# A change to a kernel

A Trainium2 kernel in raw Bass. Each change is traced through the code before it is run; then its result is given, and at the end why.

## The inputs

From the reference program:

~~~python
kernel_name = 'mk_adaln_d1_jaxref_r8_d2fa8e'
~~~

The reference program's inputs, by name, type and shape:

~~~text
L0_attn_x: float32 [2, 512, 256]
L0_attn_w_qkv: float32 [256, 768]
L0_attn_w_o: float32 [256, 256]
L0_attn_dw1: float32 [256, 1, 4, 128]
L0_attn_qkw: float32 [1, 4, 128, 4, 16]
L0_attn_dd_w: float32 [256, 1, 64]
L0_ffn_router_w: float32 [256, 8]
L0_ffn_gate_w: float32 [8, 256, 256]
L0_ffn_up_w: float32 [8, 256, 256]
L0_ffn_down_w: float32 [8, 256, 256]
L0_ffn_shared_gate_w: float32 [256, 256]
L0_ffn_shared_up_w: float32 [256, 256]
L0_ffn_shared_down_w: float32 [256, 256]
L0_c: float32 [2, 256]
L0_wmod: float32 [256, 1536]
~~~

## The kernel

This version passes the check below. Parts that the changes do not touch are left out, as marked.

~~~python
import concourse.bass as bass
from concourse import mybir
from contextlib import ExitStack, contextmanager
P = 128
F32 = mybir.dt.float32
BF16 = mybir.dt.bfloat16
ALU = mybir.AluOpType
ACT = mybir.ActivationFunctionType
AX = mybir.AxisListType
MASKED = 1e30
class Done:
    def __init__(self, sem):
        self.sem, self.base, self.n = sem, 0, 0
    def mark(self, ins, by=1):
        ins.then_inc(self.sem, by)
        self.n += by
        return self.base + self.n
    def now(self):
        return self.base + self.n
    def enter(self, var, per):
        saved = (self.base, self.n)
        self.base, self.n = self.base + self.n + var * per, 0
        return saved
    def leave(self, saved, times, per):
# ... lines 25 to 31 stand in the diff
    NT = BT // P
    TI = T // P
    KT = D // P
    C, _, M4 = qkw.shape
    N = M4 // 4
    HD = D // N
    R = 2
# ... lines 39 to 49 stand in the diff
        def sem(name):
            return ctx.enter_context(nc.semaphore(name))
        bank = [ctx.enter_context(nc.psum_tensor(f"bank{i}", [P, 512], F32)) for i in range(8)]
        xs = sb("xs", [P, NT, D])
        mod = sb("mod", [P, B, 6 * D])
        ident = sb("ident", [P, P])
        ident_b = sb("ident_b", [P, P], BF16)
        mask_b = sb("mask_b", [P, P], BF16)
        ones = sb("ones", [P, P])
# ... lines 59 to 61 left out
        rstd = sb("rstd", [P, NT])
# ... lines 63 to 65 left out
        dw1_s = early[:, KT * 3 * D:].rearrange("p (k n) -> p k n", k=KT)
        qkw_s = sb("qkw_s", [P, C, M4])
        ddw_s = sb("ddw_s", [P, KT, 64])
        woT_s = sb("woT_s", [P, KT, D])
        c_s = sb("c_s", [P, KT * B])
# ... lines 71 to 84 stand in the diff
        O = sb("O", [P, TI, D])
        Bp = sb("Bp", [P, TI, N, N])
        Vb = sb("Vb", [P, TI, D])
        QCg = sb("QCg", [P, T])
        KCg = sb("KCg", [P, T])
        Wq2 = sb("Wq2", [P, TI, R, 4])
        Wp1 = sb("Wp1", [P, TI, R, 4])
        Wk2 = sb("Wk2", [P, TI, R, 4])
        DG = sb("DG", [P, 2, TI, R, 2, P])
        VP = sb("VP", [P, 2, TI, 2, D])
        X = sb("X", [P, 4, T])
        Y = sb("Y", [P, 2, T])
        PT = sb("PT", [P, 2, T])
# ... lines 98 to 100 left out
        ou = sb("ou", [P, 2, D])
        c_rows = [Y[:, i // 2, D + P * (i % 2):D + P * (i % 2) + P] for i in range(KT * B)]
        hT = sb("hT", [P, 2, KT, P])
        h = Y[:, :, 0:D]
        late = DG[:, 1, :, :, :, :].rearrange("p a b c d -> p (a b c d)")
        gl = late[:, 0:1024].rearrange("p (a n) -> p a n", a=2)
        gh = late[:, 1024:2048].rearrange("p (a c t) -> p a c t", a=2, c=C)
        wmod_s = [QC[:, :, :].rearrange("p a b -> p (a b)")[:, 0:6 * D],
                  KC[:, :, :].rearrange("p a b -> p (a b)")[:, 0:6 * D]]
        stackv = VP[:, :, :, :, :].rearrange("p a b c d -> p (a b c d)")
# ... lines 111 to 127 stand in the diff
        c_exp, c_ready, mod_mm, mod_copied = (sem(n) for n in ("c_exp", "c_ready", "mod_mm", "mod_copied"))
        var_ready, root_ready = sem("var_ready"), sem("root_ready")
        h_ready, hT_mm, hT_ready = sem("h_ready"), sem("hT_mm"), sem("hT_ready")
        dwh_mm, g_sq, g_arg, g_tanh, g_ready = (sem(n) for n in ("dwh_mm", "g_sq", "g_arg", "g_tanh", "g_ready"))
        proj_mm, proj_copied = sem("proj_mm"), sem("proj_copied")
        stack_ready, stack_mm, stack_act, stack_dve = (sem(n) for n in ("stack_ready", "stack_mm", "stack_act", "stack_dve"))
        hh_mm, hq_copied, hk_copied = sem("hh_mm"), sem("hq_copied"), sem("hk_copied")
        rows_ready, wk2_ready, pair_ready = sem("rows_ready"), sem("wk2_ready"), sem("pair_ready")
        logit_mm, logit_read, prod_ready = sem("logit_mm"), sem("logit_read"), sem("prod_ready")
        exp_done, prob_ready, hp_added = sem("exp_done"), sem("prob_ready"), sem("hp_added")
        pt_mm, pt_ready, pv_mm, o_read = sem("pt_mm"), sem("pt_ready"), sem("pv_mm"), sem("o_read")
# ... lines 139 to 147 stand in the diff
            return (k % 8) // 2, k // 8 % 2, k % 2
        @contextmanager
        def counted(done, loop, times, per):
            with loop as var:
                saved = done.enter(var, per)
                yield var
                done.leave(saved, times, per)
        def run_groups(fori, step, lag):
            for k in range(lag):
                step(0, k, False)
            with fori(0, G - 1) as g:
                for k in range(lag, HEADS + lag):
                    step(g, k, False)
            for k in range(lag, HEADS + lag):
                step(G - 1, k, True)
        def bc(ap, axis, n):
            a = ap.unsqueeze(axis)
            shape = list(a.shape)
            shape[axis] = n
# ... lines 167 to 176 stand in the diff
            sp.dma_start(c_s[:, :].rearrange("p (k b) -> p k b", k=KT),
                         cT.rearrange("(k p) b -> p k b", p=P)).then_inc(d_c, 16)
            for k in range(KT):
                sp.dma_start(wmod_s[k], wmod[P * k:P * (k + 1), :]).then_inc(d_wm, 16)
            sp.dma_start(xs[:, :, :], x.rearrange("(a p) d -> p a d", p=P)).then_inc(d_x, 16)
            sp.dma_start(wqkv_s[:, :, :], w_qkv.rearrange("(k p) n -> p k n", p=P)).then_inc(d_w, 16)
            sp.dma_start(dw1_s[:, :, :], dw1.rearrange("(k p) n -> p k n", p=P)).then_inc(d_w, 16)
            sp.dma_start(qkw_s[:, :, :], qkw.rearrange("c k m -> k c m")).then_inc(d_w, 16)
# ... lines 185 to 201 stand in the diff
            sp.wait_ge(d_out, 16 * NT)
        @block.gpsimd
        def _(pool):
            pool.memset(ident[:, :], 0.0)
            pool.memset(mask_b[:, :], 0.0)
            pool.memset(ident_b[:, :], 0.0).then_inc(pool_done, 1)
            pool.wait_ge(pool_done, 1)
            for m in (ident, ident_b):
                pool.affine_select(out=m[:, :], in_=m[:, :], compare_op=ALU.not_equal, fill=1.0,
# ... lines 211 to 220 stand in the diff
                    pool.wait_ge(stack_act, (b + 1) * 3 * TI)
                    pool.wait_ge(stack_dve, (b + 1) * 2 * TI)
                    for p in range(2):
                        def copy_rows(dst, c, i):
                            src = W[:, bass.ds(b * TI, TI), bass.ds(g * 4 + (c * M4 + i * N + 2 * p), N + 2)]
                            for r in range(R):
                                last = pool.tensor_copy(dst[:, :, r, 2 * p:2 * p + 2], src[:, :, r * N:r * N + 2])
                            return last
                        pool.wait_ge(pair_ready, bg * 2 + p + C_ONE)
# ... lines 230 to 239 left out
                        for s in range(TI):
                            for r in range(R):
                                pool.tensor_tensor(DG[:, p, s, r, :, :], bc(ident[:, :], 1, 2),
                                                   bc(Wk2[:, s, r, 2 * p:2 * p + 2], 2, P), ALU.mult)
                            for j in range(2):
                                m = g * 4 + (2 * p + j)
                                last = pool.tensor_tensor(
                                    VP[:, p, s, j, :].rearrange("p (n h) -> p n h", n=N),
# ... lines 248 to 258 stand in the diff
            for i in range(3 * B):
                act.wait_ge(mod_mm, i + 1)
                act.activation(mod[:, i // 3, 512 * (i % 3):512 * (i % 3) + 512], bank[i][:, :], ACT.Copy).then_inc(mod_copied, 1)
            def root(i, n):
# ... lines 263 to 265 left out
            with act.Fori(0, B) as b:
                for t in range(TI):
# ... lines 268 to 270 left out
                    act.activation(hT[:, p, :, :], bk[0][:, 0:D].rearrange("p (k t) -> p k t", k=KT), ACT.Copy).then_inc(hT_ready, 1)
# ... lines 272 to 282 left out
            with act.Fori(0, B) as b:
# ... lines 284 to 298 left out
                def step(g, k, last):
                    base = (b * G + g) * HEADS
                    def product(k):
                        t, p, j = at(k)
                        if k % 8 == 0:
                            act.wait_ge(pair_ready, (b * G + g) * 2 + (k // 8 + 1 + C_ONE))
                        act.wait_ge(logit_read, base + (k - 1 + C_LOGIT))
                        act.activation(Y[:, k % 2, 0:P * (t + 1)], HQ[:, 0, TRI[t]:TRI[t + 1]], ACT.Copy,
                                       scale=Wq2[:, t, 0, 2 * p + j:2 * p + j + 1]).then_inc(prod_ready, 1)
                    def exponential(k):
                        t, p, j = at(k)
                        xk = X[:, k % 4, 0:P * (t + 1)]
                        act.wait_ge(logit_read, base + (k + 1 + C_LOGIT))
                        act.activation(xk, xk, ACT.Exp, bias=rowmin[:, k % 4:k % 4 + 1], scale=-1.0,
                                       accum_out=rowsum[:, k % 4:k % 4 + 1]).then_inc(exp_done, 1)
                    def transposed(k):
                        t, p, j = at(k)
                        act.wait_ge(pt_mm, base + (k + 1 + C_PT))
                        act.wait_ge(pv_mm, base + (k - 1 + C_PV))
                        act.activation(PT[:, k % 2, 0:P * (t + 1)], bank[4 + k % 2][:, 0:P * (t + 1)], ACT.Copy).then_inc(pt_ready, 1)
                    if k == 0:
                        product(0)
                    if k + 1 < HEADS or not last:
                        product(k + 1)
                    if k < HEADS or not last:
                        exponential(k)
                    if k >= 2 and (k - 2 < HEADS or not last):
                        transposed(k - 2)
                run_groups(act.Fori, step, 2)
                for t in range(TI):
                    for r in range(R):
                        act.wait_ge(hp_mm, b * 8 + (2 * t + r + 1))
                        act.activation(X[:, r, 0:P * (t + 1)], bank[r][:, 0:P * (t + 1)], ACT.Copy).then_inc(hp_ready, 1)
                    act.wait_ge(oT_mm, b * TI + t + 1)
                    act.activation(hT[:, 0, :, :], bank[3][:, 0:D].rearrange("p (k t) -> p k t", k=KT), ACT.Copy).then_inc(oT_ready, 1)
            root(2, NT)
            for t in range(NT):
                act.wait_ge(h2_mm, t + 1)
# ... lines 337 to 362 stand in the diff
            def wait(v):
                dve.wait_ge(dve_done, v)
            dve.sem_inc(logit_read, C_LOGIT)
# ... lines 366 to 371 stand in the diff
            wait(done.mark(dve.tensor_scalar(c_e[:, 1, :], c_e[:, 0, :], 1.0, None, ALU.add)))
            wait(done.mark(dve.reciprocal(c_e[:, 2, :], c_e[:, 1, :])))
            wait(done.mark(dve.tensor_tensor(c_e[:, 0, :], c_e[:, 2, :], c_s[:, :], ALU.mult)))
            for i in range(KT * B):
                ins = dve.tensor_scalar(c_rows[i], ones[:, :], c_e[:, 0, i:i + 1], None, ALU.mult)
            ins.then_inc(c_ready, 1)
            def layernorm_stats():
                for t in range(NT):
                    v = done.mark(dve.bn_stats(stats[:, t, :], xs[:, t, :]))
# ... lines 381 to 384 left out
                dve.tensor_scalar(nw[:, 0, 0:NT], mean_var[:, :, 1], LN_EPS, None, ALU.add).then_inc(var_ready, 1)
# ... lines 386 to 398 left out
            for o in (2, 5):
                gate = mod[:, :, o * D:(o + 1) * D]
                up, low = (sq[:, i * B * D:(i + 1) * B * D].rearrange("p (b d) -> p b d", b=B) for i in range(2))
# ... lines 402 to 406 left out
            def modulated(dst, tile, b, scale, shift):
                wait(done.mark(dve.tensor_scalar(dst, xs[:, tile, :], mean_var[:, tile, 0:1], rstd[:, bass.ds(tile, 1)], ALU.subtract, ALU.mult)))
                wait(done.mark(dve.tensor_tensor(dst, dst, mod[:, b, scale * D:(scale + 1) * D], ALU.mult)))
                return dve.tensor_tensor(dst, dst, mod[:, b, shift * D:(shift + 1) * D], ALU.add)
            PER = 3 * TI
# ... lines 412 to 440 left out
            with dve.Fori(0, B) as b:
# ... lines 442 to 534 left out
                def fori(lo, hi):
                    return counted(done, dve.Fori(lo, hi), hi - lo, PER_G)
                run_groups(fori, step, 6)
                wait(done.now())
                for t in range(TI):
# ... lines 540 to 542 left out
                    for r in range(R):
                        ins = dve.tensor_tensor(ou[:, r, :].rearrange("p (n h) -> p n h", n=N),
                                                bank[2][:, r * D:(r + 1) * D].rearrange("p (n h) -> p n h", n=N),
                                                bc(w[:, 2, 2 + r, :], 2, HD), ALU.mult)
                    wait(done.mark(ins))
                    wait(done.mark(dve.tensor_tensor(O[:, t, :], O[:, t, :], ou[:, 0, :], ALU.add)))
                    dve.tensor_tensor(O[:, t, :], O[:, t, :], ou[:, 1, :], ALU.add).then_inc(o_ready, 1)
                    dve.wait_ge(ao_mm, tile + 1)
                    wait(done.mark(dve.tensor_tensor(ou[:, 0, :], bank[3][:, D:2 * D], mod[:, b, 2 * D:3 * D], ALU.mult)))
                    dve.tensor_tensor(xs[:, tile, :], xs[:, tile, :], ou[:, 0, :], ALU.add).then_inc(x1_ready, 1)
                done.leave(saved_b, B, PER_B)
            dve.wait_ge(x1_ready, NT)
# ... lines 555 to 563 stand in the diff
            dve.tensor_tensor(rone[:, :, :], rl[:, :, :], bc(rbest[:, :], 2, E), ALU.is_equal).then_inc(r_max, 1)
            dve.wait_ge(r_max, 1)
# ... lines 566 to 595 stand in the diff
            pe.sem_inc(pt_mm, C_PT)
            pe.sem_inc(pv_mm, C_PV)
            pe.sem_inc(hmT_mm, C_E)
            pe.sem_inc(dn_mm, C_E)
            pe.wait_ge(c_ready, 1)
            pe.wait_ge(d_wm, 16 * KT)
            for b in range(B):
                for j in range(3):
                    for k in range(KT):
                        mm = pe.matmul(bank[3 * b + j][:, :], c_rows[k * B + b], wmod_s[k][:, 512 * j:512 * j + 512], start=(k == 0), stop=(k == KT - 1))
                    mm.then_inc(mod_mm, 1)
            pe.wait_ge(pool_ready, 1)
            pe.wait_ge(d_w, 16 * 6)
            pe.wait_ge(mod_copied, 3 * B)
            with pe.Fori(0, B) as b:
                for t in range(TI):
# ... lines 612 to 615 left out
                    for k in range(KT):
                        mm = pe.transpose(bk[0][:, k * P:(k + 1) * P], h[:, p, k * P:(k + 1) * P], ident[:, :])
                    mm.then_inc(hT_mm, 1)
                    pe.wait_ge(hT_ready, tile + 1)
                    for c in range(C):
                        for k in range(KT):
                            mm = pe.matmul(bk[2][:, c * P:(c + 1) * P], dw1_s[:, k, c * P:(c + 1) * P], hT[:, p, k, :], start=(k == 0), stop=(k == KT - 1))
# ... lines 623 to 634 left out
            with pe.Fori(0, B) as b:
# ... lines 636 to 667 left out
                def step(g, k, last):
                    base = (b * G + g) * HEADS
                    def logits(k):
                        t, p, j = at(k)
                        row = 32 * (2 * p + j)
                        bk = bank[k % 4]
                        if k % 8 == 0:
                            pe.wait_ge(pair_ready, (b * G + g) * 2 + (k // 8 + 1 + C_ONE))
                        pe.wait_ge(logit_read, base + (k - 3 + C_LOGIT))
                        pe.matmul(bk[:, 0:P * (t + 1)], QCg[row:row + 32, P * t:P * (t + 1)], KCg[row:row + 32, 0:P * (t + 1)],
                                  start=True, stop=False, tile_position=(row, 0))
                        for s in range(t + 1):
                            for r in range(R):
                                off = TRK[s] + P * (t - s)
                                pe.matmul(bk[:, s * P:(s + 1) * P], HK[:, r, off:off + P], DG[:, p, s, r, j, :], start=False, stop=False)
                        pe.matmul(bk[:, t * P:(t + 1) * P], ident_b[:, :], mask_b[:, :], start=False, stop=True).then_inc(logit_mm, 1)
                    def transposes(k):
                        t, p, j = at(k)
                        pe.wait_ge(prob_ready, base + (k + 1))
                        pe.wait_ge(pt_ready, base + (k - 1 + C_E))
                        for s in range(t + 1):
                            mm = pe.transpose(bank[4 + k % 2][:, s * P:(s + 1) * P], X[:, k % 4, s * P:(s + 1) * P], ident[:, :])
                        mm.then_inc(pt_mm, 1)
                    def values(k):
                        t, p, j = at(k)
                        u = k // 2
                        bk = bank[6 + u % 2]
                        if j == 0:
                            pe.wait_ge(o_read, (b * G + g) * 8 + (u - 1 + C_O))
                        pe.wait_ge(pt_ready, base + (k + 1 + C_E))
                        for s in range(t + 1):
                            pe.matmul(bk[:, 0:D], PT[:, k % 2, s * P:(s + 1) * P], VP[:, p, s, j, :],
                                      start=(j == 0 and s == 0), stop=(j == 1 and s == t), skip_group_check=True)
                        for s in range(t + 1):
                            mm = pe.matmul(bk[:, D + j * HD:D + (j + 1) * HD], PT[:, k % 2, s * P:(s + 1) * P], Vb[:, s, bass.ds((g * 4 + (2 * p + j)) * HD, HD)],
                                           start=False, stop=(s == t), skip_group_check=True)
                        mm.then_inc(pv_mm, 1)
                    if k < HEADS or not last:
                        logits(k)
                    if k >= 2 and (k - 2 < HEADS or not last):
                        transposes(k - 2)
                    if k >= 3:
                        values(k - 3)
                run_groups(pe.Fori, step, 3)
                pe.wait_ge(hp_added, (b + 1) * G * HEADS + C_HP)
                for t in range(TI):
# ... lines 714 to 716 left out
                    for r in range(R):
                        for s in range(t + 1):
                            mm = pe.transpose(bank[r][:, s * P:(s + 1) * P], Hp[:, r, TRI[t] + s * P:TRI[t] + (s + 1) * P], ident[:, :])
                        mm.then_inc(hp_mm, 1)
                    pe.wait_ge(hp_ready, b * 8 + (2 * t + 2))
                    for r in range(R):
                        for s in range(t + 1):
                            mm = pe.matmul(bank[2][:, r * D:(r + 1) * D], X[:, r, s * P:(s + 1) * P], Vb[:, s, :], start=(s == 0), stop=(s == t))
                    mm.then_inc(hv_mm, 1)
                    pe.wait_ge(o_ready, tile + 1)
                    for k in range(KT):
                        mm = pe.transpose(bank[3][:, k * P:(k + 1) * P], O[:, t, k * P:(k + 1) * P], ident[:, :])
                    mm.then_inc(oT_mm, 1)
                    pe.wait_ge(oT_ready, tile + 1)
                    for k in range(KT):
                        mm = pe.matmul(bank[3][:, D:2 * D], hT[:, 0, k, :], woT_s[:, k, :], start=(k == 0), stop=(k == KT - 1))
                    mm.then_inc(ao_mm, 1)
            for t in range(NT):
                pe.wait_ge(h2_ready, t + 1)
# ... lines 736 to 742 stand in the diff
                for k in range(KT):
# ... lines 744 to 784 stand in the diff
    import numpy as np
    import concourse.bacc as bacc
    from concourse import mybir as mb
    from concourse.bass_utils import run_bass_kernel_spmd
    x = np.asarray(L0_attn_x)
    b, t, d = x.shape
    laid_out = [
# ... lines 792 to 802 left out
        ("shared_up", np.asarray(L0_ffn_shared_up_w)),
        ("shared_down", np.asarray(L0_ffn_shared_down_w)),
        ("cT", np.asarray(L0_c).T),
        ("wmod", np.asarray(L0_wmod)),
    ]
    nc = bacc.Bacc("TRN2", target_bir_lowering=False, num_devices=1)
    arrays, args = {}, []
    for name, a in laid_out:
# ... lines 811 to 816 stand in the diff
    return r.results[0]["out_x"].reshape(b, t, d)
~~~

## The check

Each version is built for the chip and then run in the instruction-level simulator with its race detector on. The run must end, and the outputs must be finite and agree with the reference within bounds. A version can fail by a data race, a semaphore race, a deadlock, NaN or inf, wrong values, a read of memory that it has not written, or a refusal by the build. The simulator fills memory that was never written with NaN and refuses most reads of bytes that still belong to an earlier tile.

## Change 1, to the kernel above

~~~diff
--- before.py
+++ after.py
@@ -25,7 +25,7 @@
         assert self.n == per, (self.n, per)
         self.base, self.n = saved[0], saved[1] + times * per
 def adaln_layer(nc, x, w_qkv, w_oT, dw1, qkw, dd_w, router_w, gate_w, up_w, down_w,
-                shared_gate, shared_up, shared_down, cT, wmod, out):
+                shared_gate, shared_up, shared_down, cT, wmod, slots_in, slots_out, out):
     BT, D = x.shape
     B = cT.shape[1]
     T = BT // B
@@ -39,11 +39,14 @@
     G = N // 4
     E = router_w.shape[1]
     F = gate_w.shape[2]
+    NSLOT = slots_in.shape[0] // P
+    EW = KT * 2 * F + (F // P) * D
     QSCALE = -float(HD) ** -0.5
     LN_EPS, RMS_EPS = 1e-5, 1e-6
     TRI = [P * (t * (t + 1) // 2) for t in range(TI + 1)]
     TRK = [P * (TI * s - s * (s - 1) // 2) for s in range(TI + 1)]
     assert D == 256 and N == 16 and C == 4 and TI == 4 and F == D and E == 8
+    assert NSLOT * P >= BT + E * (P - 1) and NSLOT % 4 == 0
     with ExitStack() as ctx:
         def sb(name, shape, dt=F32):
             return ctx.enter_context(nc.sbuf_tensor(name, shape, dt))
@@ -71,14 +74,21 @@
         c_e = sb("c_e", [P, 3, KT * B])
         W = sb("W", [P, NT, C * M4])
         DD = sb("DD", [P, NT, 64])
-        QK = sb("QK", [P, NT, 2 * D])
-        V = sb("V", [P, NT, D])
+        big = sb("big", [P, E * EW])
+        cut = [0]
+        def part(*shape):
+            n = shape[0] * shape[1]
+            cut[0] += n
+            return big[:, cut[0] - n:cut[0]].rearrange("p (a b) -> p a b", a=shape[0])
+        V = part(NT, D)
+        QK = part(NT, 2 * D)
+        QT = part(KT, T)
+        KTr = part(KT, T)
+        QW = part(R * KT, T)
+        KW = part(R * KT, T)
+        assert cut[0] <= E * EW
         QC = sb("QC", [P, G, T])
         KC = sb("KC", [P, G, T])
-        QT = sb("QT", [P, KT, T])
-        KTr = sb("KTr", [P, KT, T])
-        QW = sb("QW", [P, R * KT, T])
-        KW = sb("KW", [P, R * KT, T])
         HQ = sb("HQ", [P, R, TRI[TI]])
         HK = sb("HK", [P, R, TRK[TI]])
         Hp = early[:, :].rearrange("p (r n) -> p r n", r=R)
@@ -111,17 +121,36 @@
         stack = [stackv[:, 512 * i:512 * i + 512] for i in range(5)]
         sq = DG[:, 0, :, :, :, :].rearrange("p a b c d -> p (a b c d)")[:, 0:1024]
         bt = DG[:, 1, :, :, :, :].rearrange("p a b c d -> p (a b c d)")[:, 0:512]
-        gu_s = QK[:, :, :].rearrange("p a b -> p (a b)")
-        x2T = QW[:, 0:KT * 2, :].rearrange("p (k a) t -> p k (a t)", k=KT)
+        shared_s = QC[:, :, :].rearrange("p a b -> p (a b)")[:, 0:EW]
+        x2T = late.rearrange("p (k t) -> p k t", k=KT)
+        rows = stackv[:, 0:NT * D].rearrange("p (t d) -> p t d", d=D)
+        back = stackv[:, NT * D:2 * NT * D].rearrange("p (t d) -> p t d", d=D)
+        zeros = stackv[:, 3 * 1024:3 * 1024 + D]
+        RING = 4
+        slot_x = sq.rearrange("p (r d) -> p r d", r=RING)
+        slot_y = Bp[:, :, :, :].rearrange("p s m n -> p s (m n)")
+        slot_xT = O[:, 0:2, :].rearrange("p s (k t) -> p s k t", k=KT)
         rl = sb("rl", [P, NT, E])
         rbest = sb("rbest", [P, NT])
         rone = sb("rone", [P, NT, E])
+        rank = sb("rank", [P, NT, E])
         eio = sb("eio", [P, E])
-        half = sb("half", [P, NT, E + 1])
-        pick = sb("pick", [P, NT, E + 1])
         rw_s = sb("rw_s", [P, KT, E])
+        before = sb("before", [P, P])
+        start_of = sb("start_of", [P, NT])
+        below = sb("below", [P, E, E])
+        slot_no = sb("slot_no", [P, NSLOT])
+        tiles_of = sb("tiles_of", [P, 3, E])
+        ecmp = sb("ecmp", [P, NSLOT * E])
+        slot_e = sb("slot_e", [P, NSLOT])
+        slot_expert = sb("slot_expert", [P, NSLOT], mybir.dt.int32)
+        row_f = sb("row_f", [P, NT])
+        row_of = sb("row_of", [P, NT], mybir.dt.uint32)
         d_x, d_c, d_wm, d_w, d_out = (sem(n) for n in ("d_x", "d_c", "d_wm", "d_w", "d_out"))
-        d_gu = [sem("d_gu0"), sem("d_gu1")]
+        d_zero, d_gu, d_shared, d_scatter = sem("d_zero"), sem("d_gu"), sem("d_shared"), sem("d_scatter")
+        d_slot = [sem(f"d_slot{i}") for i in range(RING)]
+        d_y = [sem(f"d_y{i}") for i in range(RING)]
+        d_back = [sem(f"d_back{i}") for i in range(NT)]
         dve_done, pool_done = sem("dve_done"), sem("pool_done")
         dve_step, pe_step = sem("dve_step"), sem("pe_step")
         pool_ready, ones_ready = sem("pool_ready"), sem("ones_ready")
@@ -139,9 +168,11 @@
         hp_mm, hp_ready, hv_mm = sem("hp_mm"), sem("hp_ready"), sem("hv_mm")
         o_ready, oT_mm, oT_ready, ao_mm, x1_ready = (sem(n) for n in ("o_ready", "oT_mm", "oT_ready", "ao_mm", "x1_ready"))
         h2_ready, h2_mm, h2_T, r_mm, r_max = (sem(n) for n in ("h2_ready", "h2_mm", "h2_T", "r_mm", "r_max"))
-        half_ready, pick_ready = sem("half_ready"), sem("pick_ready")
-        gu_mm, th_ready, hm_ready, hmT_mm, hmT_ready, dn_mm, out_ready = (
-            sem(n) for n in ("gu_mm", "th_ready", "hm_ready", "hmT_mm", "hmT_ready", "dn_mm", "out_ready"))
+        half_ready, one_ready, rank_mm, rows_scaled, route_ready, slot_known = (
+            sem(n) for n in ("half_ready", "one_ready", "rank_mm", "rows_scaled", "route_ready", "slot_known"))
+        xT_mm, xT_ready, y_ready, zeros_ready = sem("xT_mm"), sem("xT_ready"), sem("y_ready"), sem("zeros_ready")
+        gu_mm, th_ready, hm_ready, hmT_mm, hmT_ready, dn_mm, dn_read, out_ready = (
+            sem(n) for n in ("gu_mm", "th_ready", "hm_ready", "hmT_mm", "hmT_ready", "dn_mm", "dn_read", "out_ready"))
         C_LOGIT, C_PT, C_PV, C_EXP, C_HP, C_O, C_ONE, C_E = 4, 4, 16, 16, 16, 2, 1, 2
         HEADS = 16
         def at(k):
@@ -167,10 +198,24 @@
             return a.broadcast_to(shape)
         def weights_of(tile):
             return W[:, bass.ds(tile, 1), :].rearrange("p a (c i n) -> p (a c) i n", c=C, i=4)
-        def expert_slot(slot):
-            base = slot * 6 * D
-            return (gu_s[:, base:base + 4 * D].rearrange("p (k n) -> p k n", k=KT),
-                    gu_s[:, base + 4 * D:base + 6 * D].rearrange("p (k n) -> p k n", k=KT))
+        def expert_weights(base, e=None):
+            if e is None:
+                w = base
+            else:
+                w = base[:, bass.ds(e * EW, EW)]
+            return (w[:, 0:2 * KT * F].rearrange("p (k n) -> p k n", k=KT),
+                    w[:, 2 * KT * F:EW].rearrange("p (k n) -> p k n", k=F // P))
+        LAG = 3
+        def run_experts(fori, step):
+            for j in range(-NT, LAG):
+                step(0, j, False)
+            with fori(0, NSLOT // RING - 1) as i:
+                for j in range(LAG, RING + LAG):
+                    step(i, j, False)
+            for j in range(LAG, RING + LAG):
+                step(NSLOT // RING - 1, j, True)
+        def there(j, last):
+            return j >= -NT and (j < RING or not last)
         block = ctx.enter_context(nc.Block())
         @block.sync
         def _(sp):
@@ -185,17 +230,25 @@
             sp.dma_start(ddw_s[:, :, :], dd_w.rearrange("(k p) n -> p k n", p=P)).then_inc(d_w, 16)
             sp.dma_start(woT_s[:, :, :], w_oT.rearrange("(k p) n -> p k n", p=P)).then_inc(d_w, 16)
             sp.dma_start(rw_s[:, :, :], router_w.rearrange("(k p) n -> p k n", p=P)).then_inc(d_w, 16)
-            def load_expert(slot, gate, up, down):
-                g, d = expert_slot(slot)
-                sp.dma_start(g[:, :, 0:D], gate.rearrange("(k p) n -> p k n", p=P)).then_inc(d_gu[slot], 16)
-                sp.dma_start(g[:, :, D:2 * D], up.rearrange("(k p) n -> p k n", p=P)).then_inc(d_gu[slot], 16)
-                sp.dma_start(d, down.rearrange("(k p) n -> p k n", p=P)).then_inc(d_gu[slot], 16)
-            sp.wait_ge(stack_mm, 5 * NT)
-            load_expert(0, shared_gate, shared_up, shared_down)
-            load_expert(1, gate_w[0], up_w[0], down_w[0])
-            for e in range(1, E):
-                sp.wait_ge(dn_mm, C_E + NT * e)
-                load_expert((e + 1) % 2, gate_w[e], up_w[e], down_w[e])
+            sp.wait_ge(zeros_ready, 1)
+            sp.dma_start(slots_in.rearrange("(a p) d -> p a d", p=P), bc(zeros, 1, NSLOT)).then_inc(d_zero, 16)
+            def load_expert(base, gate, up, down, landed):
+                g, d = expert_weights(base)
+                sp.dma_start(g[:, :, 0:F], gate.rearrange("(k p) n -> p k n", p=P)).then_inc(landed, 16)
+                sp.dma_start(g[:, :, F:2 * F], up.rearrange("(k p) n -> p k n", p=P)).then_inc(landed, 16)
+                sp.dma_start(d, down.rearrange("(k p) n -> p k n", p=P)).then_inc(landed, 16)
+            sp.wait_ge(hh_mm, B * 16)
+            sp.wait_ge(hk_copied, B * 8)
+            for e in range(E):
+                load_expert(big[:, e * EW:(e + 1) * EW], gate_w[e], up_w[e], down_w[e], d_gu)
+            sp.wait_ge(pair_ready, B * G * 2 + C_ONE)
+            load_expert(shared_s, shared_gate, shared_up, shared_down, d_shared)
+            for r in range(RING):
+                sp.sem_inc(d_y[r], 16)
+            with sp.Fori(0, NSLOT // RING) as i:
+                for r in range(RING):
+                    sp.wait_ge(y_ready, i * RING + (r + 1))
+                    sp.dma_start(slots_out[bass.ds(i * (RING * P) + r * P, P), :], slot_y[:, r, :]).then_inc(d_y[r], 16)
             for t in range(NT):
                 sp.wait_ge(out_ready, t + 1)
                 sp.dma_start(out[P * t:P * (t + 1), :], xs[:, t, :]).then_inc(d_out, 16)
@@ -211,10 +264,23 @@
                                    base=0, pattern=[[-1, P]], channel_multiplier=1)
             pool.affine_select(out=mask_b[:, :], in_=mask_b[:, :], compare_op=ALU.is_ge, fill=MASKED,
                                base=0, pattern=[[-1, P]], channel_multiplier=1)
+            pool.memset(zeros, 0.0).then_inc(zeros_ready, 1)
+            pool.memset(before[:, :], 1.0)
+            pool.memset(below[:, :, :], 1.0).then_inc(pool_done, 1)
+            pool.wait_ge(pool_done, 2)
+            pool.affine_select(out=before[:, :], in_=before[:, :], compare_op=ALU.is_ge, fill=0.0,
+                               base=-1, pattern=[[1, P]], channel_multiplier=-1)
+            pool.affine_select(out=below[:, :, :], in_=below[:, :, :], compare_op=ALU.is_ge, fill=0.0,
+                               base=-1, pattern=[[1, E], [-1, E]], channel_multiplier=0)
+            pool.iota(start_of[:, :], pattern=[[P, NT]], base=0, channel_multiplier=0,
+                      allow_small_or_imprecise_dtypes=True)
+            pool.iota(slot_no[:, :], pattern=[[1, NSLOT]], base=0, channel_multiplier=0,
+                      allow_small_or_imprecise_dtypes=True)
             pool.iota(eio[:, :], pattern=[[1, E]], base=0, channel_multiplier=0,
                       allow_small_or_imprecise_dtypes=True).then_inc(pool_ready, 1)
             pool.wait_ge(pool_ready, 1)
             pool.sem_inc(pair_ready, C_ONE)
+            pool.wait_ge(d_zero, 16)
             with pool.Fori(0, B) as b:
                 with pool.Fori(0, G) as g:
                     bg = b * G + g
@@ -248,11 +314,29 @@
                                     Vb[:, s, :].rearrange("p (n h) -> p n h", n=N),
                                     bc(Bp[:, s, bass.ds(m, 1), :].rearrange("p a n -> p (a n)"), 2, HD), ALU.mult)
                         last.then_inc(pair_ready, 1)
+            pool.wait_ge(route_ready, 1)
+            for t in range(NT):
+                pool.wait_ge(rows_scaled, t + 1)
+                pool.indirect_dma_start(out=slots_in[:, :], out_offset=bass.IndirectOffsetOnAxis(ap=row_of[:, t:t + 1], axis=0),
+                                        in_=rows[:, t, :], in_offset=None).then_inc(d_scatter, 16)
+            pool.wait_ge(d_scatter, 16 * NT)
+            for r in range(RING):
+                pool.dma_start(slot_x[:, r, :], slots_in[P * r:P * (r + 1), :]).then_inc(d_slot[r], 16)
+            with pool.Fori(0, NSLOT // RING - 1) as i:
+                for r in range(RING):
+                    pool.wait_ge(xT_mm, i * RING + (r + 1))
+                    pool.dma_start(slot_x[:, r, :], slots_in[bass.ds(i * (RING * P) + (RING + r) * P, P), :]).then_inc(d_slot[r], 16)
+            for r in range(RING):
+                pool.wait_ge(d_y[r], 16 * (NSLOT // RING + 1))
+            for t in range(NT):
+                pool.indirect_dma_start(out=back[:, t, :], out_offset=None, in_=slots_out[:, :],
+                                        in_offset=bass.IndirectOffsetOnAxis(ap=row_of[:, t:t + 1], axis=0)).then_inc(d_back[t], 16)
         @block.scalar
         def _(act):
             act.sem_inc(exp_done, C_EXP)
             act.sem_inc(pt_ready, C_E)
             act.sem_inc(hmT_ready, C_E)
+            act.sem_inc(xT_ready, C_E)
             act.sem_inc(proj_copied, C_E)
             act.wait_ge(d_c, 16)
             act.activation(c_e[:, 0, :], c_s[:, :], ACT.Exp, scale=-1.0).then_inc(c_exp, 1)
@@ -337,26 +421,26 @@
                 act.activation(x2T[:, :, P * t:P * (t + 1)], bank[t % 2][:, 0:D].rearrange("p (k t) -> p k t", k=KT), ACT.Copy).then_inc(h2_T, 1)
             act.wait_ge(r_max, 1)
             act.activation(rbest[:, :], rbest[:, :], ACT.Tanh, scale=0.5).then_inc(half_ready, 1)
-            act.wait_ge(pick_ready, 1)
-            def experts(first, count):
-                def tanh(k):
-                    e, t = first + k // NT, k % NT
-                    act.wait_ge(gu_mm, first * NT + (k + 1))
-                    act.wait_ge(hm_ready, first * NT + (k - 1 + C_E))
-                    act.activation(Y[:, t % 2, 0:F], bank[t % 2][:, 0:F], ACT.Tanh, scale=half[:, t, bass.ds(e, 1)]).then_inc(th_ready, 1)
-                def transposed(k):
-                    t = k % NT
-                    act.wait_ge(hmT_mm, first * NT + (k + 1 + C_E))
-                    act.wait_ge(dn_mm, first * NT + (k - 1 + C_E))
-                    act.activation(hT[:, t % 2, :, :], bank[2 + t % 2][:, 0:F].rearrange("p (k t) -> p k t", k=KT), ACT.Copy).then_inc(hmT_ready, 1)
-                for k in range(NT * count + 1):
-                    if k < NT * count:
-                        tanh(k)
-                    if k >= 1:
-                        transposed(k - 1)
-            experts(0, 1)
-            with act.Fori(0, E // 2) as i:
-                experts(i * 2 + 1, 2)
+            def step(i, j, last):
+                def slot_transposed(j):
+                    act.wait_ge(xT_mm, i * RING + (j + 1))
+                    act.wait_ge(gu_mm, i * RING + (NT + j - 1))
+                    act.activation(slot_xT[:, j % 2, :, :], bank[6 + j % 2][:, 0:D].rearrange("p (k t) -> p k t", k=KT), ACT.Copy).then_inc(xT_ready, 1)
+                def tanh(j):
+                    act.wait_ge(gu_mm, i * RING + (NT + j + 1))
+                    act.wait_ge(hm_ready, i * RING + (NT + j - 1 + C_E))
+                    act.activation(Y[:, j % 2, 0:F], bank[j % 2][:, 0:F], ACT.Tanh, scale=0.5).then_inc(th_ready, 1)
+                def hidden_transposed(j):
+                    act.wait_ge(hmT_mm, i * RING + (NT + j + 1 + C_E))
+                    act.wait_ge(dn_mm, i * RING + (NT + j - 1 + C_E))
+                    act.activation(hT[:, j % 2, :, :], bank[2 + j % 2][:, 0:F].rearrange("p (k t) -> p k t", k=KT), ACT.Copy).then_inc(hmT_ready, 1)
+                if j >= 0 and there(j, last):
+                    slot_transposed(j)
+                if there(j - 2, last):
+                    hidden_transposed(j - 2)
+                if there(j - 1, last):
+                    tanh(j - 1)
+            run_experts(act.Fori, step)
         @block.vector
         def _(dve):
             done = Done(dve_done)
@@ -366,6 +450,7 @@
             dve.sem_inc(o_read, C_O)
             dve.sem_inc(hp_added, C_HP)
             dve.sem_inc(hm_ready, C_E)
+            dve.sem_inc(dn_read, C_E)
             dve.memset(ones[:, :], 1.0).then_inc(ones_ready, 1)
             dve.wait_ge(ones_ready, 1)
             dve.wait_ge(c_exp, 1)
@@ -555,9 +640,7 @@
             layernorm_stats()
             rsqrt(2, NT, rstd[:, :])
             for t in range(NT):
-                if t >= 2:
-                    dve.wait_ge(h2_mm, t - 1)
-                modulated(h[:, t % 2, :], t, t // TI, 4, 3).then_inc(h2_ready, 1)
+                modulated(rows[:, t, :], t, t // TI, 4, 3).then_inc(h2_ready, 1)
             dve.wait_ge(r_mm, 1)
             wait(done.mark(dve.tensor_copy(rl[:, :, :], bank[2][:, 0:NT * E].rearrange("p (t e) -> p t e", e=E))))
             wait(done.mark(dve.tensor_reduce(rbest[:, :], rl[:, :, :], AX.X, ALU.max)))
@@ -566,30 +649,65 @@
             wait(done.mark(dve.tensor_scalar(rl[:, :, :], bc(eio[:, :], 1, NT), -float(E), None, ALU.add)))
             wait(done.mark(dve.tensor_tensor(rone[:, :, :], rone[:, :, :], rl[:, :, :], ALU.mult)))
             wait(done.mark(dve.tensor_reduce(rstd[:, :], rone[:, :, :], AX.X, ALU.min)))
-            wait(done.mark(dve.tensor_tensor(rone[:, :, :], rl[:, :, :], bc(rstd[:, :], 2, E), ALU.is_equal)))
+            dve.tensor_tensor(rone[:, :, :], rl[:, :, :], bc(rstd[:, :], 2, E), ALU.is_equal).then_inc(one_ready, 1)
+            dve.wait_ge(one_ready, 1)
             dve.wait_ge(half_ready, 1)
             wait(done.mark(dve.tensor_scalar(rbest[:, :], rbest[:, :], 0.5, 0.5, ALU.mult, ALU.add)))
-            dve.memset(half[:, :, 0:1], 0.5)
-            dve.memset(pick[:, :, 0:1], 0.5)
-            done.mark(dve.tensor_scalar(half[:, :, 1:E + 1], bc(rbest[:, :], 2, E), 0.5, None, ALU.mult))
-            wait(done.mark(dve.tensor_tensor(rone[:, :, :], rone[:, :, :], bc(rbest[:, :], 2, E), ALU.mult)))
-            dve.tensor_tensor(pick[:, :, 1:E + 1], rone[:, :, :], half[:, :, 1:E + 1], ALU.mult).then_inc(pick_ready, 1)
-            dve.wait_ge(pick_ready, 1)
-            def experts(first, count):
-                for k in range(NT * count):
-                    e, t = first + k // NT, k % NT
-                    dve.wait_ge(th_ready, first * NT + (k + 1))
-                    wait(done.mark(dve.scalar_tensor_tensor(Y[:, t % 2, 0:F], Y[:, t % 2, 0:F], 1.0, bank[t % 2][:, 0:F], ALU.add, ALU.mult)))
-                    dve.wait_ge(hmT_mm, first * NT + (k - 1 + C_E))
-                    dve.scalar_tensor_tensor(X[:, t % 2, 0:F], bank[t % 2][:, F:2 * F], pick[:, t, bass.ds(e, 1)], Y[:, t % 2, 0:F], ALU.mult, ALU.mult).then_inc(hm_ready, 1)
-            experts(0, 1)
-            with dve.Fori(0, E // 2) as i:
-                saved = done.enter(i, 2 * NT)
-                experts(i * 2 + 1, 2)
-                done.leave(saved, E // 2, 2 * NT)
-            dve.wait_ge(dn_mm, NT * (E + 1) + C_E)
             for t in range(NT):
-                wait(done.mark(dve.tensor_tensor(ou[:, t % 2, :], bank[4 + t // 2][:, (t % 2) * D:(t % 2 + 1) * D], mod[:, t // TI, 5 * D:6 * D], ALU.mult)))
+                dve.tensor_scalar(rows[:, t, :], rows[:, t, :], rbest[:, t:t + 1], None, ALU.mult).then_inc(rows_scaled, 1)
+            dve.wait_ge(rank_mm, 1)
+            cnt = bank[3][:, NT * E:(NT + 1) * E]
+            need = ecmp[:, 0:NT * E].rearrange("p (e j) -> p e j", j=NT)
+            wait(done.mark(dve.tensor_copy(rank[:, 0, :], cnt)))
+            wait(done.mark(dve.tensor_tensor(need, bc(rank[:, 0, :], 2, NT), bc(start_of[:, :], 1, E), ALU.is_gt)))
+            wait(done.mark(dve.tensor_reduce(tiles_of[:, 0, :], need, AX.X, ALU.add)))
+            prior = ecmp[:, 0:E * E].rearrange("p (e f) -> p e f", f=E)
+            wait(done.mark(dve.tensor_tensor(prior, bc(tiles_of[:, 0, :], 1, E), below[:, :, :], ALU.mult)))
+            wait(done.mark(dve.tensor_reduce(tiles_of[:, 1, :], prior, AX.X, ALU.add)))
+            v = done.mark(dve.tensor_tensor(tiles_of[:, 2, :], tiles_of[:, 0, :], tiles_of[:, 1, :], ALU.add))
+            wait(done.mark(dve.scalar_tensor_tensor(rank[:, :, :], bc(tiles_of[:, 1, :], 1, NT), float(P),
+                                                    bank[3][:, 0:NT * E].rearrange("p (t e) -> p t e", e=E), ALU.mult, ALU.add)))
+            wait(done.mark(dve.tensor_tensor(rank[:, :, :], rank[:, :, :], rone[:, :, :], ALU.mult)))
+            wait(done.mark(dve.tensor_reduce(row_f[:, :], rank[:, :, :], AX.X, ALU.add)))
+            dve.tensor_copy(row_of[:, :], row_f[:, :]).then_inc(route_ready, 1)
+            ended = ecmp[:, :].rearrange("p (s e) -> p s e", e=E)
+            wait(done.mark(dve.tensor_tensor(ended, bc(tiles_of[:, 2, :], 1, NSLOT), bc(slot_no[:, :], 2, E), ALU.is_le)))
+            wait(done.mark(dve.tensor_reduce(slot_e[:, :], ended, AX.X, ALU.add)))
+            dve.tensor_scalar(slot_expert[:, :], slot_e[:, :], float(E - 1), None, ALU.min).then_inc(slot_known, 1)
+            def step(i, j, last):
+                def hidden(j):
+                    p = j % 2
+                    dve.wait_ge(th_ready, i * RING + (NT + j + 1))
+                    wait(done.mark(dve.scalar_tensor_tensor(Y[:, p, 0:F], Y[:, p, 0:F], 1.0, bank[p][:, 0:F], ALU.add, ALU.mult)))
+                    dve.wait_ge(hmT_mm, i * RING + (NT + j - 1 + C_E))
+                    dve.scalar_tensor_tensor(X[:, p, 0:F], bank[p][:, F:2 * F], 0.5, Y[:, p, 0:F], ALU.mult, ALU.mult).then_inc(hm_ready, 1)
+                def output(j):
+                    y = bank[4 + j % 2][:, 0:D]
+                    dve.wait_ge(dn_mm, i * RING + (NT + j + 1 + C_E))
+                    if j < 0:
+                        t = NT + j
+                        dve.tensor_tensor(ou[:, t % 2, :], y, mod[:, t // TI, 5 * D:6 * D], ALU.mult).then_inc(dn_read, 1)
+                        dve.wait_ge(dn_read, t + 1 + C_E)
+                        v = done.mark(dve.tensor_tensor(xs[:, t, :], xs[:, t, :], ou[:, t % 2, :], ALU.add))
+                        wait(v)
+                    else:
+                        r = j % RING
+                        dve.wait_ge(d_y[r], (i + j // RING + 1) * 16)
+                        dve.tensor_copy(slot_y[:, r, :], y).then_inc(dn_read, 1)
+                        dve.wait_ge(dn_read, i * RING + (NT + j + 1 + C_E))
+                        dve.sem_inc(y_ready, 1)
+                if there(j - 1, last):
+                    hidden(j - 1)
+                if there(j - 3, last):
+                    output(j - 3)
+            def fori(lo, hi):
+                return counted(done, dve.Fori(lo, hi), hi - lo, RING)
+            run_experts(fori, step)
+            for t in range(NT):
+                dve.wait_ge(d_back[t], 16)
+                if t >= 2:
+                    dve.wait_ge(out_ready, t - 1)
+                wait(done.mark(dve.tensor_tensor(ou[:, t % 2, :], back[:, t, :], mod[:, t // TI, 5 * D:6 * D], ALU.mult)))
                 dve.tensor_tensor(xs[:, t, :], xs[:, t, :], ou[:, t % 2, :], ALU.add).then_inc(out_ready, 1)
         @block.tensor
         def _(pe):
@@ -736,7 +854,7 @@
                 if t >= 2:
                     pe.wait_ge(h2_T, t - 1)
                 for k in range(KT):
-                    mm = pe.transpose(bank[t % 2][:, k * P:(k + 1) * P], h[:, t % 2, k * P:(k + 1) * P], ident[:, :])
+                    mm = pe.transpose(bank[t % 2][:, k * P:(k + 1) * P], rows[:, t, k * P:(k + 1) * P], ident[:, :])
                 mm.then_inc(h2_mm, 1)
             pe.wait_ge(h2_T, NT)
             for t in range(NT):
@@ -744,41 +862,66 @@
                     mm = pe.matmul(bank[2][:, t * E:(t + 1) * E], x2T[:, k, P * t:P * (t + 1)], rw_s[:, k, :], start=(k == 0), stop=(k == KT - 1))
             mm.then_inc(r_mm, 1)
             pe.wait_ge(r_max, 1)
-            def experts(first, count, slots, landed, fresh):
-                def gate_up(k):
-                    t = k % NT
-                    w, _ = expert_slot(slots[k // NT])
-                    if t == 0:
-                        pe.wait_ge(d_gu[slots[k // NT]], landed[k // NT])
-                    pe.wait_ge(hm_ready, first * NT + (k - 1 + C_E))
+            def routing():
+                flat = rone[:, :, :].rearrange("p t e -> p (t e)")
+                pe.wait_ge(one_ready, 1)
+                pe.matmul(bank[3][:, 0:NT * E], before[:, :], flat, start=True, stop=False, skip_group_check=True)
+                for d in range(1, NT):
+                    pe.matmul(bank[3][:, d * E:NT * E], ones[:, :], flat[:, 0:(NT - d) * E], start=False, stop=(d == NT - 1), skip_group_check=True)
+                for t in range(NT):
+                    mm = pe.matmul(bank[3][:, NT * E:(NT + 1) * E], ones[:, :], flat[:, t * E:(t + 1) * E], start=False, stop=(t == NT - 1), skip_group_check=True)
+                mm.then_inc(rank_mm, 1)
+            def step(i, j, last):
+                def slot_transposes(j):
+                    r = j % RING
+                    if j == 0 and i == 0:
+                        pe.wait_ge(slot_known, 1)
+                        pe.wait_ge(d_gu, 16 * 3 * E)
+                    pe.wait_ge(d_slot[r], (i + j // RING + 1) * 16)
+                    pe.wait_ge(xT_ready, i * RING + (j - 1 + C_E))
+                    for k in range(KT):
+                        mm = pe.transpose(bank[6 + j % 2][:, k * P:(k + 1) * P], slot_x[:, r, k * P:(k + 1) * P], ident[:, :])
+                    mm.then_inc(xT_mm, 1)
+                def expert_of(j):
+                    return pe.value_load(slot_expert[0:1, bass.ds(i * RING + j, 1)], min_val=0, max_val=E - 1)
+                def gate_up(j):
+                    if j == -NT:
+                        pe.wait_ge(d_shared, 16 * 3)
+                    if j < 0:
+                        src, (w, _) = x2T[:, :, P * (NT + j):P * (NT + j + 1)], expert_weights(shared_s)
+                    else:
+                        pe.wait_ge(xT_ready, i * RING + (j + 1 + C_E))
+                        src, (w, _) = slot_xT[:, j % 2, :, :], expert_weights(big, expert_of(j))
+                    pe.wait_ge(hm_ready, i * RING + (NT + j - 1 + C_E))
                     for c in range(KT):
-                        mm = pe.matmul(bank[t % 2][:, :], x2T[:, c, P * t:P * (t + 1)], w[:, c, :], start=(c == 0), stop=(c == KT - 1))
+                        mm = pe.matmul(bank[j % 2][:, :], src[:, c, :], w[:, c, :], start=(c == 0), stop=(c == KT - 1))
                     mm.then_inc(gu_mm, 1)
-                def transposes(k):
-                    t = k % NT
-                    pe.wait_ge(hm_ready, first * NT + (k + 1 + C_E))
-                    pe.wait_ge(hmT_ready, first * NT + (k - 1 + C_E))
+                def hidden_transposes(j):
+                    pe.wait_ge(hm_ready, i * RING + (NT + j + 1 + C_E))
+                    pe.wait_ge(hmT_ready, i * RING + (NT + j - 1 + C_E))
+                    if j == -NT + 1:
+                        pe.wait_ge(route_ready, 1)
                     for c in range(KT):
-                        mm = pe.transpose(bank[2 + t % 2][:, c * P:(c + 1) * P], X[:, t % 2, c * P:(c + 1) * P], ident[:, :])
+                        mm = pe.transpose(bank[2 + j % 2][:, c * P:(c + 1) * P], X[:, j % 2, c * P:(c + 1) * P], ident[:, :])
                     mm.then_inc(hmT_mm, 1)
-                def down(k):
-                    t = k % NT
-                    _, w = expert_slot(slots[k // NT])
-                    pe.wait_ge(hmT_ready, first * NT + (k + 1 + C_E))
-                    for c in range(KT):
-                        mm = pe.matmul(bank[4 + t // 2][:, (t % 2) * D:(t % 2 + 1) * D], hT[:, t % 2, c, :], w[:, c, :],
-                                       start=(fresh and t % 2 == 0 and c == 0), stop=(c == KT - 1), skip_group_check=True)
+                def down(j):
+                    _, w = expert_weights(shared_s) if j < 0 else expert_weights(big, expert_of(j))
+                    pe.wait_ge(hmT_ready, i * RING + (NT + j + 1 + C_E))
+                    pe.wait_ge(dn_read, i * RING + (NT + j - 1 + C_E))
+                    for c in range(F // P):
+                        mm = pe.matmul(bank[4 + j % 2][:, 0:D], hT[:, j % 2, c, :], w[:, c, :], start=(c == 0), stop=(c == KT - 1))
                     mm.then_inc(dn_mm, 1)
-                for k in range(NT * count + 2):
-                    if k < NT * count:
-                        gate_up(k)
-                    if 1 <= k < NT * count + 1:
-                        transposes(k - 1)
-                    if k >= 2:
-                        down(k - 2)
-            experts(0, 1, [0], [48], True)
-            with pe.Fori(0, E // 2) as i:
-                experts(i * 2 + 1, 2, [1, 0], [i * 48 + 48, i * 48 + 96], False)
+                if j >= 0 and there(j, last):
+                    slot_transposes(j)
+                if there(j - 1, last):
+                    gate_up(j - 1)
+                if j == -NT + 1:
+                    routing()
+                if there(j - 2, last):
+                    hidden_transposes(j - 2)
+                if there(j - 3, last):
+                    down(j - 3)
+            run_experts(pe.Fori, step)
 def kernel(L0_attn_x, L0_attn_w_qkv, L0_attn_w_o, L0_attn_dw1, L0_attn_qkw, L0_attn_dd_w, L0_ffn_router_w,
            L0_ffn_gate_w, L0_ffn_up_w, L0_ffn_down_w, L0_ffn_shared_gate_w, L0_ffn_shared_up_w,
            L0_ffn_shared_down_w, L0_c, L0_wmod):
@@ -811,6 +954,9 @@
         a = np.ascontiguousarray(a)
         arrays["in_" + name] = a
         args.append(nc.dram_tensor("in_" + name, a.shape, mb.dt.from_np(a.dtype), kind="ExternalInput").ap())
+    slot_tiles = -(-(b * t + 8 * 127) // 512) * 4
+    for name in ("slots_in", "slots_out"):
+        args.append(nc.dram_tensor(name, (slot_tiles * 128, d), mb.dt.float32, kind="Internal").ap())
     out = nc.dram_tensor("out_x", (b * t, d), mb.dt.float32, kind="ExternalOutput").ap()
     adaln_layer(nc, *args, out)
     r = run_bass_kernel_spmd(nc, [arrays], core_ids=[0])
~~~

### Trace

1. The diff in order.
   - Signature: gains `slots_in`, `slots_out`. NSLOT, EW and an assert are added.
   - SBUF: V, QK, QT, KTr, QW, KW become parts of `big`. `shared_s` lies on QC, x2T on DG half 1, `slot_x` on DG half 0, rows/back/zeros on VP, `slot_y` on Bp, `slot_xT` on O. Small routing tiles and new semaphores are added.
   - sync: zero-fill DMA, all expert loads, shared load, slots_out stores.
   - gpsimd: constants, scatter, ring loads, gather.
   - scalar, vector, tensor: a `step` pipeline under `run_experts`; routing in bank 3; slots through banks 6 and 7.
   - Host: two Internal DRAM tensors.

2. Shapes. B=2, T=512, BT=1024, NT=8, so `slot_tiles` = ceil(2040/512)*4 = 16, and 2048 >= 1024+8*127 holds. EW = 2*512+2*256 = 1536, E*EW = 12288. The parts are 2048+4096+1024+1024+2048+2048 = 12288, so the assert passes exactly. `shared_s` needs 1536 of QC's 2048. x2T needs 2*1024, and DG half 1 has 4*2*2*128 = 2048. rows and back fill VP's 4096; zeros at 3072..3327 is clear of the stacks (0..2559). New small tiles cost about 1.9 KB against 0.6 KB removed. The printed buffers come to roughly 202 KB per partition, about 11 KB below the usable space the Trainium skill gives; the few unseen allocations look small.

3. Is the zero fill ordered? `pool.memset(zeros, 0.0).then_inc(zeros_ready, 1)`, sync waits for it, and gpsimd does `pool.wait_ge(d_zero, 16)` before its first VP product and long before the scatter. Both the zeros bytes and slots_in are covered by that wait.

4. Constants. `before` keeps 1 where j-p-1 >= 0, hence k<m in the contraction: an exclusive prefix. `below[e,f]` keeps f<e. Both selects come after `pool_done` reaches 2. The tensor queue waits `pool_ready`. Vector reads `below`, `start_of`, `slot_no` after r_mm, which the tensor queue posts after that wait. `ones` is covered by `c_ready`.

5. Can the big loads hit live data? `sp.wait_ge(hh_mm, B * 16)` finishes the matmuls on QW/KW, and `hk_copied` B*8 brings in its producer. The copy from V to Vb for b=1 is in omitted lines, so its place before the last `hk_copied` cannot be confirmed; nothing printed contradicts it. For QC, the tensor queue reads QCg after waiting only `pair_ready` and a `logit_read` lagging by four, so the QCg fill must precede `pair_ready`; the shared load waits for its final value 17. That is consistent.

6. h2 path. rows[t] is written by `modulated`, transposed into banks 0/1, copied by scalar into x2T. Rows are scaled in place later: does a transpose still read them? Vector passed `r_mm`, which follows `h2_T` NT, which follows every h2_mm. The scaling also keeps the arithmetic: the old `pick` was onehot*rbest*rbest/2 with tanh scale rbest/2; scaled inputs with 0.5 and 0.5 give the same product.

7. Routing accumulation in bank 3. The start=True matmul clears the bits of the whole bank, writes columns 0..63, then shifts d=1..7 add earlier tiles. Columns 64..71 use start=False with no start of their own. The Trainium skill's PSUM page says a matmul without `first_mm` overwrites where the bit is clear and adds where set, so t=0 overwrites and t=1..7 add. The group opens and ends without another start in the bank. `rank_mm` rides on the last matmul.

8. Bank 3 is also hidden_transposes' odd bank. j=-8 goes to bank 2 (its logits were copied before `r_max`); j=-7 goes to bank 3 behind `pe.wait_ge(route_ready, 1)`. Vector's last read of bank 3, the rank scalar_tensor_tensor, precedes `route_ready`. No collision. That vector operation has one PSUM tensor, the other being tiles_of in SBUF, so it is legal.

9. Routing values. `need` counts how many multiples of 128 lie below the count: ceil. tiles_of[1] is the exclusive tile sum, [2] the inclusive. row = 128*start + rank selected by rone, unique per token. slot_e counts experts ended, clipped to 7; unused slots stay zero rows. Each ecmp reuse follows a `wait`; tiles_of[2], marked without its own wait, is covered by the next larger dve_done value.

10. Pipeline, by trips. Prologue j=-8..2; loop i=0..2 with j=3..6; last i=3. Slot transposes: 0..2, 3..14, 15. Gate-up: -8..1, 2..13, 14..15. Down: -8..-1, 0..11, 12..15. Vector marks per loop trip: hidden 2..5, four, and output with j>=0 marks none, so PER=RING agrees with `leave`.

11. Buffers two deep. gate_up(j) waits hm_ready NT+j+1, the count after hidden(j-2), freeing the bank. slot_xT(j) waits gu_mm NT+j-1, exactly after gate_up(j-2). X waits hmT_mm of j-2, hT waits dn_mm of j-2, banks 4/5 wait dn_read of j-2, banks 6/7 wait xT_ready of j-2. Presets of 2 fit, including the new sem_inc on xT_ready and dn_read.

12. Deadlock? Tensor does gate_up(-8), whose hm_ready demand is 1 against preset 2, then routing; vector needs rank_mm and scalar's half_ready before entering hidden(-8). At j=0 tensor waits slot_known, d_gu 384 and d_slot[0]; gpsimd supplies the last from route_ready and rows_scaled alone. In each step scalar's hidden_transposed(j-2) needs tensor's step j, whose inputs come from step j-1. No cycle closes.

13. Shared DMA counters. d_scatter, d_gu and d_shared are awaited only at full totals. d_slot[r] reloads follow xT_mm, after tensor has consumed the earlier 16; slot 6 at i=0 waits 32, and gpsimd reloads it. d_y[r]: preset 16, slots give 32..80, and gpsimd's gather waits 80. A second store follows y_ready, itself after vector waited the first. y_ready is a sequencer increment, but vector first waits dn_read, posted by the copy.

14. Slot experts: `value_load` follows slot_known in tensor order; index reaches i*4+j = 15 at most. All sixteen slots_out tiles are stored before the gather, so no unwritten row is read. back lies on VP half 1, whose readers ended with attention.

15. Output. Shared results add into xs under `wait(v)`; then back tiles arrive through their own d_back[t]. `ou` reuse waits out_ready t-1. Sync stores xs after out_ready. Its store loop comes first and needs nothing later.

16. No printed fault remains. The riskiest new access is the expert weights landing over V and the projections, held by `sp.wait_ge(hk_copied, B * 8)`, with the V reader unseen. Next is routing's bank 3, closed by the route_ready wait. The forecast is a pass, with residual risk in the omitted V reads and in the dynamic weight address.

Verdict before the run: it passes the check (chance of passing: 77 in 100).

### Result

The version passed the check.

## Why change 1 passed

A near version failed with a data race:

~~~text
RaceCondition: Single-core race (core 0)
WRITE(VP) without proper synchronization with prior op READ(VP) that updates d_zero to 16, but this WRITE only waited on d_zero >= 0. The prior op is SDMA packets on HWDGE queue of SP (qSPDynamicHW) engines 0,1,2,3,4,5,6,7,8,9,10,11,12,13,14,15 (#10 on engine 0).
Prior Instruction I-63 :  SP DMACopy wait:S[zeros_ready]>=1 out=[dt.float32@slots_in_set:[[256, 128], [32768, 16], [1, 256]]] in=[dt.float32@VP_set+3072:[[4096, 128], [0, 16], [1, 256]]] queue=qSPDynamicHW mode=Copy oob_is_err=True cce_op=AluOpType.bypass single_packet=False ant_dge_precooked=True  update:S[d_zero]+=16
[cut]
~~~

From that version to this one (the hunks that bear on the fault; one other is left out):

~~~diff
--- before.py
+++ after.py
@@ -282,4 +281,5 @@
             pool.wait_ge(pool_ready, 1)
             pool.sem_inc(pair_ready, C_ONE)
+            pool.wait_ge(d_zero, 16)
             with pool.Fori(0, B) as b:
                 with pool.Fori(0, G) as g:
@@ -315,16 +315,16 @@
                                     bc(Bp[:, s, bass.ds(m, 1), :].rearrange("p a n -> p (a n)"), 2, HD), ALU.mult)
                         last.then_inc(pair_ready, 1)
-            for r in range(RING):
-                pool.sem_inc(d_y[r], 16)
             pool.wait_ge(route_ready, 1)
-            pool.wait_ge(d_zero, 16)
             for t in range(NT):
                 pool.wait_ge(rows_scaled, t + 1)
                 pool.indirect_dma_start(out=slots_in[:, :], out_offset=bass.IndirectOffsetOnAxis(ap=row_of[:, t:t + 1], axis=0),
                                         in_=rows[:, t, :], in_offset=None).then_inc(d_scatter, 16)
-            with pool.Fori(0, NSLOT // RING) as i:
+            pool.wait_ge(d_scatter, 16 * NT)
+            for r in range(RING):
+                pool.dma_start(slot_x[:, r, :], slots_in[P * r:P * (r + 1), :]).then_inc(d_slot[r], 16)
+            with pool.Fori(0, NSLOT // RING - 1) as i:
                 for r in range(RING):
-                    pool.wait_ge(y_ready, i * RING + (r + 1))
-                    pool.dma_start(slots_out[bass.ds(i * (RING * P) + r * P, P), :], slot_y[:, r, :]).then_inc(d_y[r], 16)
+                    pool.wait_ge(xT_mm, i * RING + (r + 1))
+                    pool.dma_start(slot_x[:, r, :], slots_in[bass.ds(i * (RING * P) + (RING + r) * P, P), :]).then_inc(d_slot[r], 16)
             for r in range(RING):
                 pool.wait_ge(d_y[r], 16 * (NSLOT // RING + 1))
~~~

The place that could most easily have broken is the zero fill. `zeros` is `stackv[:, 3 * 1024:3 * 1024 + D]`, columns 3072 to 3327 of VP. Half 1 of VP begins at 2048 and each `s` takes 512 columns, so those columns are `VP[:, 1, 2, 0, :]`, which the Pool attention loop overwrites. Sync's DMA reads them as the source that fills `slots_in`.

The near version's message names that read: `in=[dt.float32@VP_set+3072...]`, with a WRITE(VP) that "only waited on d_zero >= 0". The writer's instruction is cut. Likely it is the Pool product `VP[:, p, s, j, :]`, since the printed stacks end at column 2559.

There, `pool.wait_ge(d_zero, 16)` stood after the attention loops, before the scatter. It guarded `slots_in` but not the source bytes. This version puts the wait ahead of `pool.Fori(0, B)`, so one line orders the product after the read and the scatter after the fill.

The deciding rule, that an engine may overwrite a DMA's source only when it is synchronized with that DMA's completion, here by a wait for `d_zero` at 16, comes from the message. It fits the DMA skill page, where only the full 16 means all data landed. A chip run: not run.

The trace in hindsight. The forecast was right. Step 3 decided it: it set the `d_zero` wait before the first VP product and covered both the zeros bytes and `slots_in`, which is what the near version lacked.

Step 2 is false at "roughly 202 KB per partition, about 11 KB below": with `early` at 2560 floats, as its views fix it, it and the buffers with printed shapes sum to 204,768 bytes, 8,224 below 208 KiB. Without `early` they sum to 194,528.

Step 5 rested on omitted lines for the V readers and the QCg copy, and step 16 ranked the V readers first. The pass found no fault there in the simulator; it also settles the dynamic weight address doubt there.

To carry over. When a DMA's source is scratch space lent from a buffer that a later loop overwrites, check that the completion wait stands before that loop's first write, not merely before the first use of the DMA's destination.
